# A change to a kernel

A Trainium2 kernel in raw Bass. Each change is traced through the code before it is run; then its result is given, and at the end why.

## The inputs

From the reference program:

~~~python
kernel_name = 'mk_xattn_ffn_d1_seqx_r4_dd53a2'
~~~

The reference program's inputs, by name, type and shape:

~~~text
x: float32 [16, 100, 256]
ctx_1024: float32 [16, 361, 256]
L0_xattn_q_w: float32 [256, 256]
L0_xattn_q_b: float32 [256]
L0_xattn_k_w: float32 [256, 256]
L0_xattn_k_b: float32 [256]
L0_xattn_v_w: float32 [256, 256]
L0_xattn_v_b: float32 [256]
L0_xattn_o_w: float32 [256, 256]
L0_xattn_o_b: float32 [256]
L0_ffn_router_w: float32 [8, 256]
L0_ffn_gate_w: float32 [8, 1024, 256]
L0_ffn_up_w: float32 [8, 1024, 256]
L0_ffn_down_w: float32 [8, 256, 1024]
~~~

## The kernel

This version passes the check below. Parts that the changes do not touch are left out, as marked.

~~~python
from contextlib import ExitStack
import numpy as np
import concourse.bass as bass
from concourse import mybir
F32 = mybir.dt.float32
BF16 = mybir.dt.bfloat16
I32 = mybir.dt.int32
U32 = mybir.dt.uint32
ALU = mybir.AluOpType
ACT = mybir.ActivationFunctionType
AX = mybir.AxisListType
B, S, D = 16, 100, 256
H, DH, WINDOW = 16, 16, 64
E, FF, TOPK = 8, 1024, 2
EPS = 1e-5
TOK = B * S
P = 128
DC = D // P
HC = H // DC
FC = FF // P
NPAIR = B // 2
PT = 2 * S
QH = 4
NQ = 2 * H // QH
TILE = 128
MAXT = -(-TOK // TILE)
REGION = MAXT * TILE + TILE
RW = D + 1
MAXTILES = TOPK * TOK // TILE + E
NEG = -1e30
HF = FC // 2
C_ID, C_TRI, C_ONE, C_MASK = 0, 128, 256, 384
# ... lines 33 to 39 left out
C_ALL = C_LT + (E + 1) * E
def shape_constants():
# ... lines 42 to 45 left out
    c[:, C_ONE:C_ONE + P] = 1
# ... lines 47 to 54 left out
    for n, (t, scale) in enumerate(((cos, DH ** -0.5), (sin, DH ** -0.5), (cos, 1), (sin, 1))):
# ... lines 56 to 63 left out
    rows = np.zeros((P, B + 1), np.int32)
    rows[:, :B] = np.arange(B)[None, :] * S + p[:, None]
    rows[:, B] = TOK + p
    return c, rows
def build(nc, x, ctxT, wT, bT, brow, rwT, ffw, consts, rownum, out):
    ctx = ExitStack()
    with ctx:
        def sb(name, shape, dt=F32):
            return ctx.enter_context(nc.sbuf_tensor(name, shape, dt))
        def bank(name):
            return ctx.enter_context(nc.psum_tensor(name, [P, 512], F32))
        def sem(name):
            return ctx.enter_context(nc.semaphore(name))
        slots = nc.dram_tensor("slots", (E * REGION, RW), F32, kind="Internal").ap()
        cst = sb("cst", [P, C_ALL])
        rows_sb = sb("rows_sb", [P, B + 1], I32)
        ident = cst[:, C_ID:C_ID + P]
        ident_bf = sb("ident_bf", [P, P], BF16)
        tri_bf = sb("tri_bf", [P, P], BF16)
        ones_bf = sb("ones_bf", [P, P], BF16)
        mask_bf = sb("mask_bf", [P, QH, S], BF16)
        attw = sb("attw", [P, 4, DC, D])
        attb = sb("attb", [P, 2, DC])
        biasrow = sb("biasrow", [S, 2, D])
        rw_sb = sb("rw_sb", [P, DC, E])
        eps_exp = sb("eps_exp", [P, 2])
        x_all = sb("x_all", [S, B, D])
        ctx_all = sb("ctx_all", [P, DC, TOK])
        stats = sb("stats", [S, 2, 6])
        mv = sb("mv", [S, 2, 2])
        ve = sb("ve", [S, 2])
        rstd = sb("rstd", [S, 2])
        xn = sb("xn", [S, 2, D])
        xnT = sb("xnT", [P, DC, PT])
        proj = sb("proj", [P, 2, DC * 2, S])
        swap = sb("swap", [P, 2, DC * 2, S])
        krot = sb("krot", [P, DC * 2, S])
        qrot = sb("qrot", [P, 2, DC * 2, S])
# ... lines 102 to 108 stand in the diff
        probsT = sb("probsT", [S, 2, QH, S])
        rdenT = sb("rdenT", [P, DC, S])
        ev0 = sb("ev0", [P, DC, S])
        ev1 = sb("ev1", [P, DC, S])
        att = sb("att", [P, 2, DC, S])
        stats2 = sb("stats2", [S, 2, 6])
        mv2 = sb("mv2", [S, 2, 2])
        ve2 = sb("ve2", [S, 2])
        rstd2 = sb("rstd2", [S, 2])
# ... lines 118 to 132 stand in the diff
        place = sb("place", [S, 2, E])
        placed = sb("placed", [S, TOPK * 2, E])
        dest = sb("dest", [S, TOPK * 2])
        desti = sb("desti", [S, 2, TOPK * 2], U32)
        wacc = sb("wacc", [S, E])
        credit = sb("credit", [1, 8])
        cnt = sb("cnt", [P, E])
        cnt1 = sb("cnt1", [P, E])
        crec = sb("crec", [P, E])
        meanw = sb("meanw", [P, E])
        taili = sb("taili", [P, E], U32)
        tailrow = sb("tailrow", [P, RW])
# ... lines 145 to 149 left out
        first = sb("first", [1, E + 1], I32)
        wbuf = sb("wbuf", [P, 2, 3 * DC * FF])
        xin = sb("xin", [TILE, RW])
        idnext = sb("idnext", [TILE, 1], I32)
        idnow = sb("idnow", [TILE, 1], I32)
# ... lines 155 to 157 left out
        y_sb = sb("y_sb", [TILE, D])
        b_small = bank("b_small")
        b_proj = bank("b_proj")
        b_o = bank("b_o")
        b_s = [bank(f"b_s{n}") for n in range(3)]
        b_pt = bank("b_pt")
        b_pv = bank("b_pv")
        b_gate = [b_s[0], b_s[1]]
        b_up = [b_s[2], b_pt]
# ... lines 167 to 169 left out
        def wpart(par):
            w = wbuf[:, par]
            n = DC * FF
            return (w[:, 0:n].rearrange("p (c f) -> p c f", c=DC),
                    w[:, n:2 * n].rearrange("p (c f) -> p c f", c=DC),
                    w[:, 2 * n:3 * n].rearrange("p (f d) -> p f d", d=D))
# ... lines 176 to 184 left out
        s_var = sem("s_var")
        s_rstd = sem("s_rstd")
        s_xn = sem("s_xn")
# ... lines 188 to 199 left out
        s_max = sem("s_max")
        s_p = sem("s_p")
        s_pT = sem("s_pT")
        s_pTc = sem("s_pTc")
        s_pv = sem("s_pv")
        s_rx = sem("s_rx")
        s_rT = sem("s_rT")
# ... lines 207 to 212 stand in the diff
        s_rstd2 = sem("s_rstd2")
        s_xr = sem("s_xr")
        s_x2T = sem("s_x2T")
        s_x2Tc = sem("s_x2Tc")
        s_lg = sem("s_lg")
        s_lgc = sem("s_lgc")
        s_dl = sem("s_dl")
        s_et = sem("s_et")
        s_ch = sem("s_ch")
        s_rk = sem("s_rk")
        s_rkc = sem("s_rkc")
        s_dest = sem("s_dest")
# ... lines 225 to 230 stand in the diff
        s_ew = [sem(f"s_ew{i}") for i in range(2)]
        s_in = sem("s_in")
        s_xt = sem("s_xt")
        s_xtc = sem("s_xtc")
        s_id = sem("s_id")
        s_gate = sem("s_gate")
        s_up = sem("s_up")
        s_act = sem("s_act")
        s_h = sem("s_h")
        s_down = sem("s_down")
        s_y = sem("s_y")
        s_add = sem("s_add")
        s_idnow = sem("s_idnow")
        block = ctx.enter_context(nc.Block())
        pairs = range(NPAIR)
# ... lines 246 to 248 left out
        def _(sp):
            sp.dma_start(cst[:, :], consts).then_inc(s_cst, 16)
            sp.dma_start(x_all[:, 0:2, :], x[0:2].rearrange("b s d -> s b d")).then_inc(s_x[0], 16)
            sp.dma_start(ctx_all[:, :, tokens(0)], ctxT[:, :, tokens(0)]).then_inc(s_ctx[0], 16)
            sp.dma_start(x_all[:, 2:B, :], x[2:B].rearrange("b s d -> s b d")).then_inc(s_x[1], 16)
            sp.dma_start(ctx_all[:, :, PT:TOK], ctxT[:, :, PT:TOK]).then_inc(s_ctx[1], 16)
            sp.wait_ge(s_zero, 2)
            sp.dma_start(out[TOK:TOK + P, :], tailrow[:, 0:D]).then_inc(s_out, 16)
            def key_blocks(i):
                sp.wait_ge(s_krot, i + 1)
                if i >= 2:
                    sp.wait_ge(s_s, NQ * (i - 1))
# ... lines 261 to 266 left out
            def store_x2(i):
                sp.wait_ge(s_x2, i + 1)
                sp.dma_start(out[tokens(i), :].rearrange("(b s) d -> s b d", b=2),
                             x_all[:, 2 * i:2 * i + 2, :]).then_inc(s_out, 16)
            sp.wait_ge(s_zero, 3)
            key_blocks(0)
            for i in pairs:
                if i + 1 < NPAIR:
# ... lines 275 to 277 left out
            store_x2(NPAIR - 1)
            sp.wait_ge(s_first, 1)
            for q in s_scat:
                sp.wait_ge(q, 16 * TOPK * 2 * (NPAIR // 2))
            for e in range(E):
# ... lines 283 to 285 left out
                with sp.Fori(lo, hi) as t:
                    sp.wait_ge(s_xt, t + 1)
                    sp.wait_ge(s_id, t + 1)
                    row = nc.s_assert_within(e * REGION + (t - lo) * TILE, 0, E * REGION - TILE)
                    sp.dma_start(xin[:, :], slots[bass.ds(row, TILE), :]).then_inc(s_in, 16)
            total = sp.value_load(first[0:1, E:E + 1], min_val=1, max_val=MAXTILES)
            sp.wait_ge(s_xt, total + 1)
            sp.wait_ge(s_id, total + 1)
            sp.dma_start(xin[:, :], slots[0:TILE, :]).then_inc(s_in, 16)
            added = sp.to_reg(16 * total)
            sp.wait_ge(s_out, 16 * (NPAIR + 1))
            sp.wait_ge(s_add, added)
        @block.tensor
        def _(pe):
            def quad(n):
                return n // (H // QH), n % (H // QH)
            def scores(i, n):
                N = NQ * i + n
                b, s = quad(n)
                c = s * QH // HC
                h = s * QH % HC
# ... lines 307 to 309 left out
                if N >= 3:
                    pe.wait_ge(s_p, N - 2)
                o = b_s[N % 3][0:S, 0:QH * S]
                pe.matmul(o, ident_bf[0:S, 0:S], mask_bf[0:S].rearrange("p h s -> p (h s)"),
                          start=True, stop=False)
                pe.matmul(o, qrot[:, i % 2, 2 * c + b, :],
                          kblk[:, i % 2, c, h:h + QH, b * S:(b + 1) * S],
                          start=False, stop=True).then_inc(s_s, 1)
            def probs_transpose(N):
                pe.wait_ge(s_p, N + 1)
                pe.wait_ge(s_pTc, N)if N else None
                for h in range(QH):
                    m = pe.transpose(b_pt[0:S, h * S:(h + 1) * S], probs[:, N % 2, h, :], ident[0:S, 0:S])
                m.then_inc(s_pT, 1)
            def values(N):
                i, n = divmod(N, NQ)
                b, s = quad(n)
                c = s * QH // HC
                pe.wait_ge(s_pTc, N + 1)
                if n == 0:
                    pe.wait_ge(s_vc, i + 1)
                if s == 0 and 2 * i + b:
                    pe.wait_ge(s_att, 2 * i + b)
                for g in range(QH // 2):
                    j = (s * QH % HC) // 2 + g
                    m = pe.matmul(b_pv[32 * j:32 * j + 32, c * PT:(c + 1) * PT],
                                  v_sb[:, i % 2, b, c * P + 32 * j:c * P + 32 * j + 32],
                                  probsT[:, N % 2, 2 * g:2 * g + 2, :],
                                  start=True, stop=True)
                m.then_inc(s_pv, 1)
            def xn_transpose(i):
                pe.wait_ge(s_xn, i + 1)
                small_free()
                for b in range(2):
                    for c in range(DC):
                        m = pe.transpose(b_small[:, (2 * c + b) * S:(2 * c + b + 1) * S],
                                         xn[:, b, c * P:(c + 1) * P], ident[0:S, 0:S])
                m.then_inc(s_xnT, 1)
                small_use(s_xnTc, i + 1)
            last_small = []
            def small_free():
                if last_small:
                    pe.wait_ge(*last_small[0])
# ... lines 353 to 373 left out
            def v_project(i):
                pe.wait_ge(s_qc, i + 1)
                for b in range(2):
                    for k in range(DC):
                        t = i * PT + b * S
                        m = pe.matmul(b_proj[0:S, b * D:(b + 1) * D], ctx_all[:, k, t:t + S], wv[:, k, :],
                                      start=(k == 0), stop=(k == DC - 1))
                m.then_inc(s_v, 1)
            def den_transpose(r):
                pe.wait_ge(s_rx, r + 1)
                small_free()
                for c in range(DC):
                    m = pe.transpose(b_small[:, c * S:(c + 1) * S],
                                     rdenx[:, c * HC:(c + 1) * HC, :].rearrange("p h d -> p (h d)"),
                                     ident[0:S, 0:S])
                m.then_inc(s_rT, 1)
                small_use(s_rTc, r + 1)
            def o_project(r):
                i, b = divmod(r, 2)
                pe.wait_ge(s_att, r + 1)
                if b == 0 and i:
                    pe.wait_ge(s_x2, i)
                for k in range(DC):
                    m = pe.matmul(b_o[0:S, b * D:(b + 1) * D], att[:, b, k, :], wo[:, k, :],
                                  start=(k == 0), stop=(k == DC - 1))
                m.then_inc(s_o, 1)
            def x2_transpose(i):
                pe.wait_ge(s_xr, i + 1)
                small_free()
                for b in range(2):
                    for c in range(DC):
                        m = pe.transpose(b_small[:, (2 * b + c) * S:(2 * b + c + 1) * S],
                                         xrow[:, i % 2, b, c * P:(c + 1) * P], ident[0:S, 0:S])
                m.then_inc(s_x2T, 1)
                small_use(s_x2Tc, i + 1)
            def route_logits(i):
                pe.wait_ge(s_x2Tc, i + 1)
                for b in range(2):
                    for c in range(DC):
                        m = pe.matmul(b_small[0:S, b * E:(b + 1) * E], xn2T[:, b, c, :], rw_sb[:, c, :],
                                      start=(c == 0), stop=(c == DC - 1))
                m.then_inc(s_lg, 1)
                small_use(s_lgc, i + 1)
            def ranks(i):
                pe.wait_ge(s_ch, i + 1)
                small_free()
                o = b_small[0:S, 0:2 * E]
                pe.matmul(o, tri_bf[0:S, 0:S], chosen[:, :, :].rearrange("p b e -> p (b e)"),
                          start=True, stop=False)
                pe.matmul(o, ones_bf[0:S, 0:S], before[:, 0:2, :].rearrange("p b e -> p (b e)"),
                          start=False, stop=True).then_inc(s_rk, 1)
# ... lines 425 to 467 stand in the diff
                    m = pe.transpose(b_xt[:, c * TILE:(c + 1) * TILE], xin[:, c * P:(c + 1) * P], ident)
                m.then_inc(s_xt, 1)
            pe.wait_ge(s_first, 1)
            tile_transpose(0)
            with pe.Fori(0, E // 2) as ep:
                for par in range(2):
                    gate, up, down = wpart(par)
# ... lines 475 to 477 left out
                    loaded = pe.to_reg(16 * (ep + 1))
                    pe.wait_ge(s_first, 1)
                    pe.wait_ge(s_ew[par], loaded)
                    with pe.Fori(lo, hi) as t:
# ... lines 482 to 491 left out
                        for half in range(2):
                            pe.wait_ge(s_h, 2 * t + half + 2)
                            if half == 0:
                                pe.wait_ge(s_y, t + 1)
                            for f in range(half * HF, (half + 1) * HF):
                                m = pe.matmul(b_y[:, 0:D], hT[:, f, :], down[:, f, :],
                                              start=(f == 0), stop=(f == FC - 1))
                            if half == 0:
                                m.then_inc(s_down, 1)
                                tile_transpose(t + 1)
                            else:
                                m.then_inc(s_down, 1)
        @block.scalar
        def _(act_e):
# ... lines 506 to 510 left out
            a.dma_start(biasrow[:, :, :], brow).then_inc(s_x[0], 16)
# ... lines 512 to 515 left out
            def evac_proj(i, which, ready, done):
                a.wait_ge(ready, i + 1)
                if i >= 1:
                    a.wait_ge(s_krot if which else s_qrot, i)
                for c in range(DC):
                    m = nc.scalar.activation(proj[:, which, 2 * c:2 * c + 2, :],
                                             b_proj[:, c * PT:(c + 1) * PT].rearrange("p (b s) -> p b s", b=2),
# ... lines 523 to 547 stand in the diff
                        nc.scalar.copy(probsT[:, M % 2].rearrange("p h s -> p (h s)"),
# ... lines 549 to 555 stand in the diff
                        nc.scalar.copy(xnT[:, :, :].rearrange("p c t -> p (c t)"),
# ... lines 557 to 588 stand in the diff
                    hi = expert_silu(e)
                    a.wait_ge(s_down, 2 * hi + 1)
                    a.dma_start(wbuf[:, par], ffw[bass.ds(e + 2, 1)].rearrange("e p n -> (e p) n")
                                ).then_inc(s_ew[par], 16)
            for e in range(E - 2, E):
                expert_silu(e)
        @block.vector
        def _(v):
            V = nc.vector
            links = [0]
            def link(ins):
                links[0] += 1
                ins.then_inc(dve, 1)
                v.wait_ge(dve, links[0])
            def bc(ap, shape):
                return ap.to_broadcast(shape)
            v.wait_ge(s_cst, 16)
            V.tensor_copy(ident_bf[:, :], cst[:, C_ID:C_ID + P]).then_inc(s_setup, 1)
            V.tensor_copy(tri_bf[:, :], cst[:, C_TRI:C_TRI + P]).then_inc(s_setup, 1)
            V.tensor_copy(ones_bf[:, :], cst[:, C_ONE:C_ONE + P]).then_inc(s_setup, 1)
# ... lines 609 to 616 stand in the diff
                    links[0] += 1
                v.wait_ge(dve, links[0])
                for b in range(2):
                    ins = V.bn_aggr(m[:, b, :], st[:, b, :])
                ins.then_inc(done, 1)
            def xn_stats(i):
                v.wait_ge(s_x[min(i, 1)], 16 if i else 64)
                norm_stats(x_all[:, 2 * i:2 * i + 2, :], stats, mv, s_var)
            def xn_write(i):
                v.wait_ge(s_rstd, i + 1)
                if i:
                    v.wait_ge(s_xnT, i)
                for b in range(2):
                    ins = V.tensor_scalar(xn[:, b, :], x_all[:, 2 * i + b, :], mv[:, b, 0:1], rstd[:, b:b + 1],
                                          ALU.subtract, ALU.mult)
                ins.then_inc(s_xn, 1)
            rope = cst[:, C_ROPE:C_ROPE + 4 * S].rearrange("p (t s) -> p t s", t=4)
            def rotate(i, which, ready, o, done):
                v.wait_ge(ready, i + 1)
                src, sw = proj[:, which], swap[:, which]
                link(V.stream_shuffle(sw, src, [p ^ (DH // 2) for p in range(32)]))
                V.tensor_tensor(src, src, bc(rope[:, 2 * which:2 * which + 1, :], [P, 2 * DC, S]), ALU.mult)
                link(V.tensor_tensor(sw, sw, bc(rope[:, 2 * which + 1:2 * which + 2, :], [P, 2 * DC, S]), ALU.mult))
                V.tensor_tensor(o, src, sw, ALU.add).then_inc(done, 1)
# ... lines 641 to 644 left out
            def q_rotate(i):
                if i >= 2:
                    v.wait_ge(s_s, NQ * (i - 1))
                rotate(i, 0, s_qc, qrot[:, i % 2], s_qrot)
            def v_write(i):
                v.wait_ge(s_v, i + 1)
                if i >= 2:
                    v.wait_ge(s_pv, NQ * (i - 1))
                V.tensor_tensor(v_sb[:, i % 2], b_proj[0:S, 0:2 * D].rearrange("p (b d) -> p b d", b=2),
                                bc(biasrow[:, 0:1, :], [S, 2, D]), ALU.add).then_inc(s_vc, 1)
            def den(r):
                v.wait_ge(s_p, 4 * r + 4)
                link(V.reciprocal(rden[:, r % 2, :], psums[:, r % 2, :]))
                if r:
                    v.wait_ge(s_rT, r)
                V.tensor_copy(rdenx[:, :, :], bc(rden[:, r % 2, :].unsqueeze(2), [S, H, DH])).then_inc(s_rx, 1)
            def attend(r):
                b = r % 2
                v.wait_ge(s_pv, 4 * r + 4)
                v.wait_ge(s_rTc, r + 1)
                pv = b_pv[:, 0:DC * PT].rearrange("p (c h s) -> p c h s", c=DC, h=2)
                V.scalar_tensor_tensor(out=ev0[:, :, :], in0=pv[:, :, 0, :], scalar=cst[:, C_PAR:C_PAR + 1],
                                       in1=rdenT[:, :, :], op0=ALU.mult, op1=ALU.mult)
                link(V.scalar_tensor_tensor(out=ev1[:, :, :], in0=pv[:, :, 1, :],
                                            scalar=cst[:, C_PAR + 1:C_PAR + 2],
                                            in1=rdenT[:, :, :], op0=ALU.mult, op1=ALU.mult))
                if r >= 2:
                    v.wait_ge(s_o, r - 1)
                V.tensor_tensor(att[:, b], ev0[:, :, :], ev1[:, :, :], ALU.add).then_inc(s_att, 1)
# ... lines 674 to 680 stand in the diff
                norm_stats(xs, stats2, mv2, s_var2)
            def rows_write(i):
                v.wait_ge(s_rstd2, i + 1)
                if i >= 2:
                    v.wait_ge(s_scat[i % 2], 16 * TOPK * 2 * (i // 2))
                for b in range(2):
                    V.tensor_copy(xrow[:, i % 2, b, D:RW].bitcast(I32), rows_sb[0:S, 2 * i + b:2 * i + b + 1])
                    ins = V.tensor_scalar(xrow[:, i % 2, b, 0:D], x_all[:, 2 * i + b, :], mv2[:, b, 0:1],
                                          rstd2[:, b:b + 1], ALU.subtract, ALU.mult)
                ins.then_inc(s_xr, 1)
            def choose(i):
                v.wait_ge(s_lg, i + 1)
# ... lines 693 to 732 stand in the diff
                link(V.tensor_reduce(dest[:, :], placed[:, :, :], AX.X, ALU.add))
# ... lines 734 to 741 stand in the diff
                        v.wait_ge(s_s, N + 1)
                        if N >= 4:
                            v.wait_ge(s_p, N - 3)
                        V.tensor_reduce(negmax[:, N % 4, :],
# ... lines 746 to 778 stand in the diff
            link(V.tensor_tensor(over[:, :, :], bc(cnt[0:1, :].unsqueeze(2), [1, E, MAXT - 1]),
                                 cst[0:1, C_THR:C_LT].rearrange("p (e j) -> p e j", e=E), ALU.is_gt))
            link(V.tensor_reduce(ntile[:, :], over[:, :, :], AX.X, ALU.add))
            link(V.tensor_scalar(ntile1[:, :], ntile[:, :], 1.0, None, ALU.add))
            link(V.tensor_tensor(upto[:, :, :], bc(ntile1[:, :].unsqueeze(1), [1, E + 1, E]),
                                 cst[0:1, C_LT:C_ALL].rearrange("p (j e) -> p j e", e=E), ALU.mult))
            link(V.tensor_reduce(first_f[:, :], upto[:, :, :], AX.X, ALU.add))
# ... lines 786 to 792 stand in the diff
                V.tensor_copy(xT[:, :, :].rearrange("p c t -> p (c t)"), b_xt[:, 0:DC * TILE]).then_inc(s_xtc, 1)
            copy_xt(0)
            with v.Fori(0, E) as e:
                lo = v.value_load(first[0:1, bass.ds(e, 1)], min_val=0, max_val=MAXTILES)
                hi = v.value_load(first[0:1, bass.ds(e + 1, 1)], min_val=0, max_val=MAXTILES)
                with v.Fori(lo, hi) as t:
                    for half in range(2):
                        v.wait_ge(s_up, 2 * t + half + 1)
                        v.wait_ge(s_act, 2 * t + half + 1)
                        v.wait_ge(s_down, 2 * t + 1)
                        V.tensor_tensor(hT[:, half * HF:(half + 1) * HF, :].rearrange("p f t -> p (f t)"),
                                        b_up[half][:, :], act[:, half].rearrange("p f t -> p (f t)"),
# ... lines 805 to 811 stand in the diff
        def _(g):
            G = nc.gpsimd
            G.memset(tailrow[:, :], 0.0).then_inc(s_zero, 1)
            G.memset(eps_exp[:, :], -0.5).then_inc(s_zero, 1)
            G.memset(kblk[:, :, :, :, :].rearrange("p a c h t -> p (a c h t)"), 0.0).then_inc(s_zero, 1)
            ps = [0]
            def inverse_deviation(i, var, m, v_e, o, done, used):
                g.wait_ge(var, i + 1)
                if i:
                    g.wait_ge(used, i)
                G.tensor_scalar(v_e[:, :], m[:, :, 1], EPS, None, ALU.add).then_inc(pool_self, 1)
                ps[0] += 1
                g.wait_ge(pool_self, ps[0])
                G.tensor_tensor(o[:, :], v_e[:, :], eps_exp[0:S, :], ALU.pow).then_inc(done, 1)
            def scatter(i):
                g.wait_ge(s_dest, i + 1)
                for k in range(TOPK):
                    for b in range(2):
                        c = 2 * k + b
                        G.indirect_dma_start(slots, bass.IndirectOffsetOnAxis(desti[:, i % 2, c:c + 1], 0),
                                             xrow[:, i % 2, b, :], None).then_inc(s_scat[i % 2], 16)
# ... lines 833 to 843 stand in the diff
            g.wait_ge(pool_self, ps[0])
            g.wait_ge(s_tail, 1)
# ... lines 846 to 870 stand in the diff
                g.wait_ge(s_first, 1)
                g.wait_ge(s_add, added)
def kernel(**inputs):
    import concourse.bacc as _bacc
    from concourse.bass_utils import run_bass_kernel_spmd as _run
    def arr(n):
# ... lines 877 to 885 left out
    brow = np.ascontiguousarray(np.broadcast_to(np.stack([arr(f"L0_xattn_{n}_b") for n in "vo"]), (S, 2, D)))
# ... lines 887 to 894 left out
    out = nc.dram_tensor("out_0", (TOK + P, D), F32, kind="ExternalOutput").ap()
    build(nc, *args, out)
    r = _run(nc, [{f"in_{k}": a for k, a in host.items()}], core_ids=[0])
    return r.results[0]["out_0"][:TOK].reshape(B, S, D)
~~~

## The check

Each version is built for the chip and then run in the instruction-level simulator with its race detector on. The run must end, and the outputs must be finite and agree with the reference within bounds. A version can fail by a data race, a semaphore race, a deadlock, NaN or inf, wrong values, a read of memory that it has not written, or a refusal by the build. The simulator fills memory that was never written with NaN and refuses most reads of bytes that still belong to an earlier tile.

## Change 1, to the kernel above

~~~diff
--- before.py
+++ after.py
@@ -102,7 +102,7 @@
         kblk = sb("kblk", [P, 2, DC, HC, PT])
         v_sb = sb("v_sb", [S, 2, 2, D])
         negmax = sb("negmax", [S, 4, QH])
-        probs = sb("probs", [S, 2, QH, S])
+        probs = sb("probs", [S, 3, QH, S])
         psums = sb("psums", [S, 2, H])
         rden = sb("rden", [S, 2, H])
         rdenx = sb("rdenx", [S, H, DH])
@@ -118,15 +118,15 @@
         xrow = sb("xrow", [S, 2, 2, RW])
         xn2T = sb("xn2T", [P, 2, DC, S])
         logits = sb("logits", [S, 2, E])
-        top = sb("top", [S, 2, E])
+        top = sb("top", [S, NPAIR, 2, E])
         topi = sb("topi", [S, 2, E], U32)
         choice = sb("choice", [S, TOPK, 2])
-        sel = sb("sel", [S, 2, TOPK * 2, E])
-        delta = sb("delta", [S, TOPK, 2])
-        etop = sb("etop", [S, TOPK, 2])
-        esum = sb("esum", [S, 2])
-        erec = sb("erec", [S, 2])
-        wtop = sb("wtop", [S, TOPK, 2])
+        sel = sb("sel", [S, NPAIR, TOPK * 2, E])
+        delta = sb("delta", [S, TOPK, B])
+        etop = sb("etop", [S, TOPK, B])
+        esum = sb("esum", [S, B])
+        erec = sb("erec", [S, B])
+        wtop = sb("wtop", [S, TOPK, B])
         wsel = sb("wsel", [S, NPAIR, TOPK * 2, E])
         chosen = sb("chosen", [S, 2, E], BF16)
         before = sb("before", [S, 3, E], BF16)
@@ -207,6 +207,7 @@
         s_rTc = sem("s_rTc")
         s_att = sem("s_att")
         s_o = sem("s_o")
+        s_xob = sem("s_xob")
         s_x2 = sem("s_x2")
         s_out = sem("s_out")
         s_var2 = sem("s_var2")
@@ -225,6 +226,7 @@
         s_scat = [sem(f"s_scat{i}") for i in range(2)]
         s_wacc = sem("s_wacc")
         s_cnt = sem("s_cnt")
+        s_wsum = sem("s_wsum")
         s_tail = sem("s_tail")
         s_tails = [sem(f"s_tails{e}") for e in range(E)]
         s_first = sem("s_first")
@@ -425,43 +427,45 @@
                 small_use(s_rkc, i + 1)
             pe.wait_ge(s_cst, 16)
             pe.wait_ge(s_setup, 4)
-            for i in range(-1, NPAIR + 1):
-                cur, nxt, prv = 0 <= i < NPAIR, i + 1 < NPAIR, 0 <= i - 1
+            for i in range(-1, NPAIR + 2):
+                cur, nxt, prv, old = 0 <= i < NPAIR, i + 1 < NPAIR, 0 <= i - 1 < NPAIR, 0 <= i - 2
                 for n in range(NQ):
                     N = NQ * i + n
                     if cur:
                         scores(i, n)
-                    if 0 <= N - 1 < NQ * NPAIR:
-                        probs_transpose(N - 1)
+                    if 0 <= N - 2 < NQ * NPAIR:
+                        probs_transpose(N - 2)
+                    if n == 0 and old:
+                        route_logits(i - 2)
+                    if n == 0 and prv:
+                        o_project(2 * i - 2)
                     if n == 1 and nxt:
                         k_project(i + 1)
-                    if n == 1 and prv:
-                        den_transpose(2 * i - 1)
-                    if 0 <= N - 2 < NQ * NPAIR:
-                        values(N - 2)
-                    if n == 2 and nxt:
-                        xn_transpose(i + 1)
                     if n == 3 and nxt:
                         q_project(i + 1)
-                    if n == 3 and prv:
-                        o_project(2 * i - 1)
                     if n == 5 and nxt:
                         v_project(i + 1)
-                    if n == 5 and cur:
+                    if n == 4 and prv:
+                        o_project(2 * i - 1)
+                    if 0 <= N - 3 < NQ * NPAIR:
+                        values(N - 3)
+                    if n == 1 and nxt:
+                        xn_transpose(i + 1)
+                    if n == 2 and prv:
+                        den_transpose(2 * i - 1)
+                    if n == 3 and old:
+                        ranks(i - 2)
+                    if n == 6 and cur:
                         den_transpose(2 * i)
-                    if n == 5 and prv:
+                    if n == 7 and prv:
                         x2_transpose(i - 1)
-                    if n == 6 and prv:
-                        route_logits(i - 1)
-                    if n == 7 and cur:
-                        o_project(2 * i)
-                    if n == 7 and prv:
-                        ranks(i - 1)
+            pe.wait_ge(s_ch, NPAIR)
+            small_free()
+            pe.matmul(b_small[:, 0:E], ones_bf[0:S, :], before[:, 2, :],
+                      start=True, stop=True).then_inc(s_cnt, 1)
             pe.wait_ge(s_wacc, 1)
-            small_free()
-            pe.matmul(b_small[:, 0:E], ones_bf[0:S, :], before[:, 2, :], start=True, stop=True)
-            pe.matmul(b_small[:, E:2 * E], cst[0:S, C_ONE:C_ONE + P], wacc[:, :],
-                      start=True, stop=True).then_inc(s_cnt, 1)
+            pe.matmul(b_o[:, 0:E], cst[0:S, C_ONE:C_ONE + P], wacc[:, :],
+                      start=True, stop=True).then_inc(s_wsum, 1)
             def tile_transpose(t):
                 pe.wait_ge(s_in, 16 * (t + 1))
                 for c in range(DC):
@@ -523,25 +527,25 @@
                                              ACT.Identity, bias=attb[:, which, c:c + 1])
                 m.then_inc(done, 1)
             a.wait_ge(s_w, 16 * 3)
-            for i in range(-1, NPAIR + 1):
-                cur, nxt, prv = 0 <= i < NPAIR, i + 1 < NPAIR, 0 <= i - 1
+            for i in range(-1, NPAIR + 2):
+                cur, nxt, prv = 0 <= i < NPAIR, i + 1 < NPAIR, 0 <= i - 1 < NPAIR
                 for n in range(NQ):
                     N = NQ * i + n
                     if cur:
                         a.wait_ge(s_max, N + 1)
-                        if N >= 2:
-                            a.wait_ge(s_pT, N - 1)
+                        if N >= 3:
+                            a.wait_ge(s_pT, N - 2)
                         r = 2 * i + n // 4
                         if n % 4 == 0 and r >= 2:
                             a.wait_ge(s_rx, r - 1)
                         for h in range(QH):
                             k = n % 4 * QH + h
-                            m = nc.scalar.activation(probs[:, N % 2, h, :], b_s[N % 3][0:S, h * S:(h + 1) * S],
+                            m = nc.scalar.activation(probs[:, N % 3, h, :], b_s[N % 3][0:S, h * S:(h + 1) * S],
                                                      ACT.Exp, bias=negmax[:, N % 4, h:h + 1],
                                                      accum_out=psums[:, r % 2, k:k + 1])
                         m.then_inc(s_p, 1)
-                    if 0 <= N - 1 < NQ * NPAIR:
-                        M = N - 1
+                    if 0 <= N - 2 < NQ * NPAIR:
+                        M = N - 2
                         a.wait_ge(s_pT, M + 1)
                         if M >= 2:
                             a.wait_ge(s_pv, M - 1)
@@ -549,7 +553,6 @@
                                        b_pt[0:S, 0:QH * S]).then_inc(s_pTc, 1)
                     if n == 1 and nxt:
                         evac_proj(i + 1, 1, s_k, s_kc)
-                    if n == 2 and nxt:
                         a.wait_ge(s_xnT, i + 2)
                         if i >= 0:
                             a.wait_ge(s_q, i + 1)
@@ -557,32 +560,37 @@
                                        b_small[:, 0:DC * PT]).then_inc(s_xnTc, 1)
                     if n == 3 and nxt:
                         evac_proj(i + 1, 0, s_q, s_qc)
-                    for r in ([2 * i - 1] if n == 1 and prv else []) + ([2 * i] if n == 5 and cur else []):
+                    for r in ([2 * i - 1] if n == 2 and prv else []) + ([2 * i] if n == 6 and cur else []):
                         a.wait_ge(s_rT, r + 1)
                         if r >= 1:
                             a.wait_ge(s_att, r)
                         nc.scalar.copy(rdenT[:, :, :].rearrange("p c s -> p (c s)"),
                                        b_small[:, 0:DC * S]).then_inc(s_rTc, 1)
-                    if n == 5 and prv:
+                    if n == 7 and prv:
                         a.wait_ge(s_x2T, i)
                         if i >= 2:
                             a.wait_ge(s_lg, i - 1)
                         nc.scalar.copy(xn2T[:, :, :, :].rearrange("p b c s -> p (b c s)"),
                                        b_small[:, 0:DC * PT]).then_inc(s_x2Tc, 1)
-                    if n == 7 and prv:
-                        a.wait_ge(s_dl, i)
-                        nc.scalar.activation(etop[:, :, :], delta[:, :, :], ACT.Exp).then_inc(s_et, 1)
+            a.wait_ge(s_dl, 1)
+            nc.scalar.activation(etop[:, :, :], delta[:, :, :], ACT.Exp).then_inc(s_et, 1)
             a.wait_ge(s_first, 1)
+            def take_ids(t):
+                a.wait_ge(s_in, 16 * (t + 1))
+                a.wait_ge(s_idnow, t + 1)
+                nc.scalar.copy(idnext[:, :], xin[:, D:RW].bitcast(I32)).then_inc(s_id, 1)
             def expert_silu(e):
                 lo = a.value_load(first[0:1, bass.ds(e, 1)], min_val=0, max_val=MAXTILES)
                 hi = a.value_load(first[0:1, bass.ds(e + 1, 1)], min_val=0, max_val=MAXTILES)
                 with a.Fori(lo, hi) as t:
+                    take_ids(t + 1)
                     for half in range(2):
                         a.wait_ge(s_gate, 2 * t + half + 1)
                         a.wait_ge(s_h, 2 * t + half + 1)
                         nc.scalar.activation(act[:, half].rearrange("p f t -> p (f t)"),
                                              b_gate[half][:, :], ACT.Silu).then_inc(s_act, 1)
                 return hi
+            take_ids(0)
             with a.Fori(0, E // 2 - 1) as ep:
                 for par in range(2):
                     e = 2 * ep + par
@@ -609,8 +617,6 @@
             V.tensor_copy(mask_bf[:, :, :],
                           bc(cst[:, C_MASK:C_MASK + S].unsqueeze(1), [P, QH, S])).then_inc(s_setup, 1)
             link(V.memset(before[:, :, :], 0.0))
-            for n, free in enumerate((s_xt, s_id, s_y, s_h, s_down)):
-                V.memset(credit[:, n:n + 1], 0.0).then_inc(free, 1)
             def norm_stats(src, st, m, done):
                 for b in range(2):
                     V.bn_stats(st[:, b, :], src[:, b, :]).then_inc(dve, 1)
@@ -674,7 +680,7 @@
             def residual(i):
                 v.wait_ge(s_o, 2 * i + 2)
                 xs = x_all[:, 2 * i:2 * i + 2, :]
-                link(V.tensor_tensor(xs, xs, bc(biasrow[:, 1:2, :], [S, 2, D]), ALU.add))
+                v.wait_ge(s_xob, i + 1)
                 ins = V.tensor_tensor(xs, b_o[0:S, 0:2 * D].rearrange("p (b d) -> p b d", b=2), xs, ALU.add)
                 ins.then_inc(s_x2, 1)
                 v.wait_ge(s_x2, i + 1)
@@ -693,40 +699,32 @@
                 V.tensor_copy(logits[:, :, :].rearrange("p b e -> p (b e)"), b_small[0:S, 0:2 * E]).then_inc(s_lgc, 1)
                 v.wait_ge(s_lgc, i + 1)
                 for b in range(2):
-                    V.max(top[:, b, :], logits[:, b, :]).then_inc(dve, 1)
+                    V.max(top[:, i, b, :], logits[:, b, :]).then_inc(dve, 1)
                     links[0] += 1
                 v.wait_ge(dve, links[0])
-                V.tensor_tensor(delta[:, :, :].rearrange("p k b -> p b k"), top[:, :, 0:TOPK],
-                                bc(top[:, :, 0:1], [S, 2, TOPK]), ALU.subtract).then_inc(s_dl, 1)
                 for b in range(2):
-                    V.max_index(topi[:, b, :], top[:, b, :], logits[:, b, :]).then_inc(dve, 1)
+                    V.max_index(topi[:, b, :], top[:, i, b, :], logits[:, b, :]).then_inc(dve, 1)
                     links[0] += 1
+            def choose_masks(i):
                 v.wait_ge(dve, links[0])
                 link(V.tensor_copy(choice[:, :, :].rearrange("p k b -> p b k"), topi[:, :, 0:TOPK]))
-                if i:
-                    v.wait_ge(s_rk, i)
-                m = sel[:, i % 2]
+                m = sel[:, i]
+                V.tensor_copy(before[:, 0, :], before[:, 2, :])
                 link(V.tensor_tensor(m, bc(cst[0:S, C_EXP:C_EXP + E].unsqueeze(1), [S, 4, E]),
                                      bc(choice[:, :, :].rearrange("p k b -> p (k b)").unsqueeze(2), [S, 4, E]),
                                      ALU.is_equal))
-                V.tensor_copy(before[:, 0, :], before[:, 2, :])
+            def choose_counts(i):
+                m = sel[:, i]
                 link(V.tensor_tensor(chosen[:, :, :], m[:, 0:2, :], m[:, 2:4, :], ALU.add))
                 link(V.tensor_tensor(before[:, 1, :], before[:, 0, :], chosen[:, 0, :], ALU.add))
                 V.tensor_tensor(before[:, 2, :], before[:, 1, :], chosen[:, 1, :], ALU.add).then_inc(s_ch, 1)
-                v.wait_ge(s_et, i + 1)
-                link(V.tensor_tensor(esum[:, :], etop[:, 0, :], etop[:, 1, :], ALU.add))
-                link(V.reciprocal(erec[:, :], esum[:, :]))
-                link(V.tensor_tensor(wtop[:, :, :], etop[:, :, :], bc(erec[:, :].unsqueeze(1), [S, TOPK, 2]), ALU.mult))
-                link(V.tensor_tensor(wsel[:, i], m,
-                                     bc(wtop[:, :, :].rearrange("p k b -> p (k b)").unsqueeze(2), [S, 4, E]),
-                                     ALU.mult))
             def places(i):
                 v.wait_ge(s_rk, i + 1)
                 V.tensor_tensor(place[:, :, :], b_small[0:S, 0:2 * E].rearrange("p (b e) -> p b e", b=2),
                                 bc(cst[0:S, C_BASE:C_BASE + E].unsqueeze(1), [S, 2, E]), ALU.add
                                 ).then_inc(s_rkc, 1)
                 v.wait_ge(s_rkc, i + 1)
-                m = sel[:, i % 2]
+                m = sel[:, i]
                 for k in range(TOPK):
                     ins = V.tensor_tensor(placed[:, 2 * k:2 * k + 2, :], m[:, 2 * k:2 * k + 2, :], place[:, :, :], ALU.mult)
                 link(ins)
@@ -734,8 +732,11 @@
                 if i >= 2:
                     v.wait_ge(s_scat[i % 2], 16 * TOPK * 2 * (i // 2))
                 V.tensor_copy(desti[:, i % 2, :], dest[:, :]).then_inc(s_dest, 1)
+            for n, free in enumerate((s_xt, s_id, s_y, s_h, s_down, s_idnow)):
+                V.memset(credit[:, n:n + 1], 0.0).then_inc(free, 1)
+            xn_stats(0)
             for i in range(-1, NPAIR + 2):
-                cur, nxt, prv = 0 <= i < NPAIR, i + 1 < NPAIR, 0 <= i - 1 < NPAIR
+                cur, nxt, prv, old = 0 <= i < NPAIR, i + 1 < NPAIR, 0 <= i - 1 < NPAIR, 0 <= i - 2
                 for n in range(NQ):
                     N = NQ * i + n
                     if cur:
@@ -746,33 +747,39 @@
                                         b_s[N % 3][0:S, 0:QH * S].rearrange("p (h s) -> p h s", h=QH),
                                         AX.X, ALU.max, negate=True).then_inc(s_max, 1)
                     if n == 0 and nxt:
-                        xn_stats(i + 1)
-                    if n == 0 and prv:
+                        xn_write(i + 1)
+                    if n == 1 and prv:
                         den(2 * i - 1)
-                    if n == 0 and 0 <= i - 2 < NPAIR:
-                        places(i - 2)
-                    if n == 1 and nxt:
-                        xn_write(i + 1)
-                    if n == 2 and prv:
-                        attend(2 * i - 1)
+                    if n == 1 and old:
+                        choose(i - 2)
+                    if n == 2 and old:
+                        choose_masks(i - 2)
                     if n == 2 and nxt:
                         k_rotate(i + 1)
-                    if n == 4 and prv:
-                        residual(i - 1)
-                    if n == 4 and cur:
-                        den(2 * i)
+                    if n == 3 and old:
+                        choose_counts(i - 2)
+                    if n == 3 and prv:
+                        attend(2 * i - 1)
+                    if n == 4 and old:
+                        places(i - 2)
                     if n == 4 and nxt:
                         q_rotate(i + 1)
+                    if n == 5 and cur:
+                        den(2 * i)
                     if n == 5 and prv:
-                        rows_write(i - 1)
+                        residual(i - 1)
                     if n == 6 and nxt:
                         v_write(i + 1)
                     if n == 6 and cur:
                         attend(2 * i)
                     if n == 7 and prv:
-                        choose(i - 1)
-            V.tensor_reduce(wacc[:, :], wsel[:, :, :, :].rearrange("p i k e -> p e (i k)"), AX.X,
-                            ALU.add).then_inc(s_wacc, 1)
+                        rows_write(i - 1)
+                    if n == 7 and i + 2 < NPAIR:
+                        xn_stats(i + 2)
+            V.tensor_tensor(delta[:, :, :].rearrange("p k t -> p t k"),
+                            top[:, :, :, 0:TOPK].rearrange("p i b k -> p (i b) k"),
+                            bc(top[:, :, :, 0:1].rearrange("p i b k -> p (i b) k"), [S, B, TOPK]),
+                            ALU.subtract).then_inc(s_dl, 1)
             v.wait_ge(s_cnt, 1)
             link(V.tensor_copy(cnt[:, :], b_small[:, 0:E]))
             V.tensor_tensor(taili[:, :], cnt[:, :], cst[:, C_TAIL:C_TAIL + E], ALU.add).then_inc(s_tail, 1)
@@ -786,7 +793,19 @@
             V.tensor_copy(first[:, :], first_f[:, :]).then_inc(s_first, 1)
             link(V.tensor_scalar(cnt1[:, :], cnt[:, :], 1.0, None, ALU.max))
             link(V.reciprocal(crec[:, :], cnt1[:, :]))
-            link(V.tensor_tensor(meanw[:, :], b_small[:, E:2 * E], crec[:, :], ALU.mult))
+            v.wait_ge(s_et, 1)
+            link(V.tensor_tensor(esum[:, :], etop[:, 0, :], etop[:, 1, :], ALU.add))
+            link(V.reciprocal(erec[:, :], esum[:, :]))
+            link(V.tensor_tensor(wtop[:, :, :], etop[:, :, :], bc(erec[:, :].unsqueeze(1), [S, TOPK, B]), ALU.mult))
+            for k in range(TOPK):
+                ins = V.tensor_tensor(wsel[:, :, 2 * k:2 * k + 2, :], sel[:, :, 2 * k:2 * k + 2, :],
+                                      bc(wtop[:, k, :].rearrange("p (i b) -> p i b", b=2).unsqueeze(3),
+                                         [S, NPAIR, 2, E]), ALU.mult)
+            link(ins)
+            V.tensor_reduce(wacc[:, :], wsel[:, :, :, :].rearrange("p i k e -> p e (i k)"), AX.X,
+                            ALU.add).then_inc(s_wacc, 1)
+            v.wait_ge(s_wsum, 1)
+            link(V.tensor_tensor(meanw[:, :], b_o[:, 0:E], crec[:, :], ALU.mult))
             v.wait_ge(s_first, 1)
             def copy_xt(t):
                 v.wait_ge(s_xt, t + 2)
@@ -805,7 +824,7 @@
                                         ALU.mult).then_inc(s_h, 1)
                     copy_xt(t + 1)
                     v.wait_ge(s_down, 2 * t + 3)
-                    v.wait_ge(s_idnow, t + 1)
+                    v.wait_ge(s_idnow, t + 2)
                     V.tensor_scalar(y_sb[:, :], b_y[:, 0:D], meanw[:, bass.ds(e, 1)], None,
                                     ALU.mult).then_inc(s_y, 1)
         @block.gpsimd
@@ -833,11 +852,17 @@
             g.wait_ge(s_zero, 3)
             for i in range(-1, NPAIR + 2):
                 if i + 1 < NPAIR:
-                    inverse_deviation(i + 1, s_var, mv, ve, rstd, s_rstd, s_xn)
+                    if i == -1:
+                        inverse_deviation(0, s_var, mv, ve, rstd, s_rstd, s_xn)
+                    g.wait_ge(s_xn, i + 2)
+                    xs = x_all[:, 2 * i + 2:2 * i + 4, :]
+                    G.tensor_tensor(xs, xs, biasrow[:, 1:2, :].to_broadcast([S, 2, D]), ALU.add).then_inc(s_xob, 1)
                 if 0 <= i - 2 < NPAIR:
                     scatter(i - 2)
                 if 0 <= i - 1 < NPAIR:
                     inverse_deviation(i - 1, s_var2, mv2, ve2, rstd2, s_rstd2, s_xr)
+                if i + 2 < NPAIR:
+                    inverse_deviation(i + 2, s_var, mv, ve, rstd, s_rstd, s_xn)
             g.wait_ge(s_out, 16)
             G.tensor_copy(tailrow[:, D:RW].bitcast(I32), rows_sb[:, B:B + 1]).then_inc(pool_self, 1)
             ps[0] += 1
@@ -846,25 +871,17 @@
             for e in range(E):
                 G.indirect_dma_start(slots, bass.IndirectOffsetOnAxis(taili[:, e:e + 1], 0),
                                      tailrow[:, :], None).then_inc(s_tails[e], 16)
-            def take_ids(arrived):
-                g.wait_ge(s_first, 1)
-                g.wait_ge(s_in, arrived)
-                G.tensor_copy(idnext[:, :], xin[:, D:RW].bitcast(I32)).then_inc(s_id, 1)
             g.wait_ge(s_first, 1)
             total = g.value_load(first[0:1, E:E + 1], min_val=1, max_val=MAXTILES)
             g.wait_ge(s_out, 16 * (NPAIR + 1))
-            take_ids(16)
             with g.Fori(0, total) as t:
-                taken, copied = g.to_reg(t + 2), g.to_reg(t + 1)
-                arrived, added = g.to_reg(16 * (t + 2)), g.to_reg(16 * (t + 1))
+                taken, added = g.to_reg(t + 2), g.to_reg(16 * (t + 1))
                 g.wait_ge(s_first, 1)
                 g.wait_ge(s_id, taken)
                 G.tensor_copy(idnow[:, :], idnext[:, :]).then_inc(s_idnow, 1)
                 g.wait_ge(s_first, 1)
-                g.wait_ge(s_idnow, copied)
-                take_ids(arrived)
-                g.wait_ge(s_first, 1)
                 g.wait_ge(s_y, taken)
+                g.wait_ge(s_idnow, taken)
                 G.indirect_dma_start(out, bass.IndirectOffsetOnAxis(idnow[:, 0:1], 0), y_sb[:, :], None,
                                      bounds_check=TOK + P - 1, oob_is_err=True,
                                      compute_op=ALU.add).then_inc(s_add, 16)
~~~

### Trace

1. Hunks, in order.
- `probs` goes from 2 to 3 slots.
- `top`, `sel`, `delta`, `etop`, `esum`, `erec`, `wtop` grow to all pairs.
- `s_xob` and `s_wsum` are new semaphores.
- PE loop: trips -1..9. `probs_transpose(N - 2)`, `values(N - 3)`, `route_logits`, `ranks`, both `o_project` calls, `den_transpose` and `x2_transpose` move. The count matmul stays in `b_small`; the weight sum goes to `b_o`.
- ScalarE loop: writes `probs[:, N % 3]`, waits `s_pT` at N - 2, copies M = N - 2, moves the rdenT and xn2T copies, and does one final `etop`. `take_ids` moves here.
- VectorE: credits move and gain `s_idnow`; `choose` is split in three; the routing weights move to the tail; the slot table changes.
- Pool: adds the bias into `x_all` (`s_xob`), reorders `inverse_deviation`, and loses `take_ids`.

2. Space. `probs` gains 1600 bytes per partition. `sel` goes from 256 to 1024 bytes, `top` from 64 to 512, and the rest gain a few hundred at most. The full total cannot be formed, because some allocations are left out.

3. Bias add. Pool's `G.tensor_tensor(xs, xs, biasrow...)` follows `g.wait_ge(s_xn, i + 2)`. For trip -1 that is `s_xn` ≥ 1, raised by `xn_write(0)`, which comes after VectorE waited for `s_x[0]` at 64, where the biasrow load counts. Is un-biased x still needed? `xn_write` was its last reader. `residual(i)` waits `s_xob` ≥ i + 1. Closed by those two waits.

4. Pool order against VectorE. Trip 1 needs `s_xn` ≥ 3 (VectorE pair 1, n=0), then `s_var2` ≥ 1 (`residual(0)`, pair 1, n=5), then `s_var` ≥ 4 (`xn_stats(3)`, pair 1, n=7). `rows_write(0)` at n=7 needs `s_rstd2`, which Pool gives before it asks for `s_var`. No cycle.

5. `b_small` chain in a middle pair i. PE uses it for logits (n=0), xn (1), rden (2), ranks (3), rden (6) and x2 (7). Its readers are `choose` (VectorE 1), ScalarE 1, ScalarE 2, `places` (VectorE 4), ScalarE 6 and ScalarE 7. `route_logits(i - 2)` has no `small_free()`, yet it waits `s_x2Tc`, the release of the last user. Every reader runs before the engine needs the next product. The last count matmul meets `small_free()` with `s_rkc` at 8.

6. Attention chain. `values(8i)` runs at PE n=3 and waits `s_att` ≥ 2i. `attend(2i - 1)` at VectorE n=3 needs `s_pv` ≥ 8i, met at PE n=2, and `s_rTc` ≥ 2i, met at ScalarE n=2. `values(8i + 4)` at n=7 needs `attend(2i)` at VectorE n=6, which needs `values(8i + 3)` at PE n=6. `o_project(2i - 2)` at n=0 needs `s_x2` ≥ i - 1, from `residual(i - 2)` at n=5 of the pair before. No deadlock.

7. The probs slots. ScalarE now writes `nc.scalar.activation(probs[:, N % 3, h, :], ...)`. Who reads it? `probs_transpose(N)` does: `m = pe.transpose(b_pt[0:S, h * S:(h + 1) * S], probs[:, N % 2, h, :], ...)`. No hunk covers that line: the PE hunk begins after it, at `small_use(s_rkc, i + 1)`. So the writer rotates over three slots and the reader over two.

8. By hand, as N: written slot / read slot. 0: 0/0. 1: 1/1. 2: 2/0. 3: 0/1. 4: 1/0. 5: 2/1. 6: 0/0. Slots 0 and 1 have been written by the time they are first read, so no unwritten memory is read.

9. Transpose 2 reads slot 0. Which data is there? It waits `s_p` ≥ 3 and `s_pTc` ≥ 2. `s_pTc` = 2 comes from the copy of M = 1, in ScalarE slot 3, after the exps of N = 3 on the same queue. ScalarE is strict FIFO, as the Trainium skill's page on PSUM states, and the kernel already lets one increment stand for four exps. So slot 0 holds the probabilities of N = 3, and the values come out wrong, though finite.

10. Is each read at least ordered with the writes? The guard is `if N >= 3: a.wait_ge(s_pT, N - 2)`, so exp N needs only transposes 0..N - 3. Exp M + 2 is therefore not held by transpose M. It hits the read slot when (M + 2) % 3 equals M % 2. M=0: 2 against 0. M=1: 0 against 1. M=2: 1 against 0. M=3: 2 against 1. M=4: 0 against 0, a clash.

11. Follow M = 4, N = 6. In slot 6 PE issues `scores(0, 6)`, then `probs_transpose(4)`, which waits `s_p` ≥ 5 and `s_pTc` ≥ 4 (the copy of 3, ScalarE slot 5). ScalarE slot 6 waits `s_max` ≥ 7 and `s_pT` ≥ 4, which is only transposes 0..3. Does `s_max` 7 carry an order? VectorE waits `s_s` ≥ 7, raised by `scores(0, 6)`, before transpose 4 in PE order. It also waits `s_p` ≥ 3. VectorE slots 4 and 5 add `q_rotate(1)` and `den(0)`, whose inputs come from PE work before slot 6. The `s_rx` wait needs n % 4 == 0, so it does not apply at N = 6.

12. Nothing orders the read of `probs[:, 0]` by transpose 4 with the write of `probs[:, 0]` by exp 6. They share all bytes of the slot, and they sit on two engines. The engines are independent processors ordered only by semaphores, as the Trainium skill's architecture page says. The same clash returns at M = 5: exp 7 writes slot 1 and transpose 5 reads slot 1.

13. Tail. `wacc` is summed after `s_et` and the `link`s. The `b_o` matmul waits `s_wacc`, after VectorE has read `b_o` for the last residual. `take_ids` waits `s_idnow` ≥ t + 1 with one credit, Pool's copy waits `s_id` ≥ t + 2, and `y_sb` waits `s_idnow` ≥ t + 2. The counts agree with the credits.

14. Weighing. The rotation mismatch gives two symptoms: wrong values, seen only when the outputs are compared at the end, and an unordered write and read of `probs` in pair 0, slot 6. A race detector that goes by ordering meets the second during the run, far ahead of the comparison. If the detector needed real overlap, wrong values would remain. Forecast: a data race on `probs` between ScalarE and PE.

Verdict before the run: it fails with a data race (chance of passing: 2 in 100).

### Result

The version failed with a data race.

~~~text
RaceCondition: Single-core race (core 0)
WRITE(probs) without proper synchronization with prior op READ(probs) which is PE instruction #69, but this WRITE is only synchronized with PE instructions through #68.
Prior Instruction I-685 :  PE Matmult wait:S[s_pTc]>=4 out=[dt.float32@b_pt_set:[[512, 100], [1, 100]]] in=[dt.float32@cst_set:[[1078, 100], [1, 100]], dt.float32@probs_set:[[1200, 100], [1, 100]]] start_tensor_calc=True stop_tensor_calc=True is_transpose=True tile_size=(128, 128) tile_position=(0, 0) 
Current Instruction I-2096 : ACT Activation wait:S[s_pT]>=4 out=[dt.float32@probs_set:[[1200, 100], [1, 100]], dt.float32@psums_set+24:[[32, 100], [1, 1]]] in=[dt.float32@b_s0_set:[[512, 100], [1, 100]], dt.float32@negmax_set+8:[[16, 100], [1, 1]], 1, 0] func=ActivationFunctionType.Exp 
~~~

## Trying a fix

Step 12 found this fault, on the lines of steps 7 to 11. READ(probs), PE instruction #69, is I-685 with `s_pTc` ≥ 4: transpose 4. The WRITE, I-2096 with `s_pT` ≥ 4, is exp 6, synchronized through #68 only. The reader must use the writer's three-slot rotation.

~~~diff
--- before.py
+++ after.py
@@ -322,5 +322,5 @@
                 pe.wait_ge(s_pTc, N)if N else None
                 for h in range(QH):
-                    m = pe.transpose(b_pt[0:S, h * S:(h + 1) * S], probs[:, N % 2, h, :], ident[0:S, 0:S])
+                    m = pe.transpose(b_pt[0:S, h * S:(h + 1) * S], probs[:, N % 3, h, :], ident[0:S, 0:S])
                 m.then_inc(s_pT, 1)
             def values(N):
~~~

With `N % 3` on both sides, exp N overwrites the slot that transpose N - 3 read, and `s_pT` ≥ N - 2 counts exactly that transpose. The wait on `s_p` ≥ N + 1 then covers the data being read. No count, allocation or queue order changes, so no new deadlock arises. `probsT` keeps two slots, guarded by `s_pv`. The remaining risk is a second fault in the reordered routing, the moved `take_ids` or lines left out, which the early stop could have hidden. Chance of passing: 87 in 100.

The patched version passed the check.

The run confirms that reader and writer on one modulus pass the whole check; the patched version was not run on a chip. The patch cures the fault: each transpose now reads the slot that its own exp wrote, and the relaxed wait stays as it was. It adds no wait and gives up no part of the change. A return to two slots with the tighter wait would also order each write after the slot's last reader (not run), but takes that part back.

## Why change 1 failed

The rule that decides comes from the code: a write to a slot that another engine reads must be ordered, by its own wait or by a chain of other waits, after every earlier read of that slot by that engine. Before change 1, both sides used `% 2` and the guard was `s_pT` ≥ N - 1, which covers transpose N - 2, the last reader of that slot.

A chip would be harmed too: engines are ordered only by semaphores, and the wrong values of step 9 need no race (not run).

The trace in hindsight. The trace reached the real cause. Step 7 decided it, by finding the writer on three slots and the reader on two, and steps 10 to 12 named the pair that the message reports.

Step 9's wrong values follow from the code, and the patched version, which reads the slot written for the same N, passes the comparison. The pass also settles, for the simulator, the doubts closed in steps 3 to 6 and 13, and the space total left open in step 2. Step 3's 64 rests partly on loads in left-out lines.

To carry over. When the slot count or the reuse wait of a rotating buffer changes, check that every reader takes the slot that holds its own data, including readers outside the diff. Then check that each write is ordered, by its own wait or by a chain of others, after another engine's earlier reads of its slot. If writer and reader differ in modulus, follow them over one full common cycle.
